# A change to a kernel

A Trainium2 kernel in raw Bass. Each change is traced through the code before it is run; then its result is given, and at the end why.

## The inputs

From the reference program:

~~~python
kernel_name = 'mk_seq_postln_d1_jaxref_r4_3b8f8a'
~~~

The reference program's inputs, by name, type and shape:

~~~text
L0_attn_hidden_states: float32 [8, 512, 512]
L0_attn_in_proj_w: float32 [2048, 512]
L0_attn_conv_w: float32 [1024, 4]
L0_attn_conv_b: float32 [1024]
L0_attn_x_proj_w: float32 [64, 1024]
L0_attn_dt_proj_w: float32 [1024, 32]
L0_attn_dt_proj_b: float32 [1024]
L0_attn_A_log: float32 [1024, 16]
L0_attn_D: float32 [1024]
L0_attn_out_proj_w: float32 [512, 1024]
L0_ffn_gate_w: float32 [8, 512]
L0_ffn_expert_w: float32 [8, 512, 512]
L0_ffn_expert_b: float32 [8, 512]
~~~

## The kernel

This version passes the check below. Parts that the changes do not touch are left out, as marked.

~~~python
from contextlib import ExitStack
import concourse.bass as bass
from concourse import mybir
ALU = mybir.AluOpType
ACT = mybir.ActivationFunctionType
F32 = mybir.dt.float32
U32 = mybir.dt.uint32
I32 = mybir.dt.int32
AX = mybir.AxisListType
P = 128
NB = 8
L = 512
DM = 512
DI = 2 * DM
NS = 16
RANK = DM // 16
TAPS = 4
NE = 8
TOP = 2
KD = DM // P
ND = DI // P
NT = L // P
KX = RANK + 2 * NS
HALF = DI // DM
EPS = 1e-5
TILES = (TOP * L + NE * (P - 1)) // P
FORI = 3
USES_BANK = ("z", "yT", "out", "x1T", "gate", "count", "rank", "wT", "bias", "xsT", "moe", "x", "xproj", "Ct", "yinit", "dt")
QUARTERS = ND // 2
STEPS = NS * QUARTERS
NH = HALF * NT
BANKS = 3
Z_SLOTS = 4
def each(name, n):
    return [(name, j) for j in range(n)]
def by_half(name):
    return [(name, h, t) for h in range(HALF) for t in range(NT)]
EPI = [("load_res",)] + by_half("out") + by_half("yT") + by_half("z") + [("ln1",), ("ln1x",)] + each("x1T", NT) \
    + [("gate",), ("count",), ("rank",), ("place",)] + each("scatter", NT) + [("load_E",), ("route",), ("wT",)] + each("xsT", TILES) \
    + each("bias", NT) + each("moe", TILES) + each("gather", NT) + each("combine", NT) + [("ln2",), ("ln2x",), ("store",)]
PRO = [("load_hx",)] + each("x", ND) + each("sig", ND) + [("load_hz",)] + each("xproj", 2) + [("Ct",)] + each("skip", ND) + each("yinit", ND) + each("dt", ND)
def needs(x):
    name, k = x[0], x[-1] if len(x) == 2 else 0
    i = x[1] * NT + x[2] if len(x) == 3 else None
    def half(name, i):
        return (name, i // NT, i % NT)
    if name == "z":
        return [(half("yT", i - Z_SLOTS), 0), (half("z", i - 1), 2 if i == NT else 0)]
    if name == "yT":
        return [(half("z", i), 3), (half("out", i - 4), 0)]
    if name == "out":
        return [(half("yT", i), 2), (half("out", i - 1), 2 if i == NT else 0)]
    return {
        "ln1": [(half("out", HALF * NT - 1), 1)], "ln1x": [(("ln1",), 3)], "x1T": [(("ln1x",), 1 + (k > 1))], "gate": [(("x1T", NT - 1), 2)],
        "count": [(("gate",), 3)], "rank": [(("count",), 0)], "place": [(("rank",), 1)], "scatter": [(("place",), 2 + (k == NT - 1))],
        "load_E": [(("place",), 1)], "route": [(("place",), 1)], "wT": [(("route",), 1)],
        "bias": [(("wT",), 2), (("scatter", NT - 1), 3), (("bias", k - 1), 3)] if name == "bias" else [],
        "xsT": [(("scatter", NT - 1), 3), (("xsT", k - 2), 2), (("moe", k - 4), 0)] if name == "xsT" else [],
        "moe": [(("xsT", k), 2), (("moe", k - 2), 2)] if name == "moe" else [],
        "gather": [(("moe", TILES - 1), 4)], "combine": [(("gather", NT - 1), 3 + k // 2)], "ln2": [(("combine", NT - 1), 0)],
        "ln2x": [(("ln2",), 2)], "store": [(("ln2x",), 0)],
        "load_hx": [(half("z", HALF * NT - 1), 0)], "load_hz_e": [(half("z", HALF * NT - 1), 0)],
        "x": [(("load_hx",), 3), (("x", k - 1), 1), (("x", k - 2), 3)] if name == "x" else [],
        "sig": [(("x", k), 4)], "load_hz": [(("x", ND - 1), 0)], "xproj": [(("sig", ND - 1), 4)], "Ct": [(("xproj", 1), 2)],
        "yinit": [(("skip", k), 2)] if name == "yinit" else [],
        "skip": [(("sig", ND - 2 + k), 5) if k < 2 else (("yinit", k - 2), 1)] if name == "skip" else [],
        "dt": [(("xproj", 1), 2), (("yinit", ND - 1), 1), (("dt", k - 1), 1), (("dt", k - 2), 3)] if name == "dt" else [],
    }.get(name, [])
SHARES = {"z": 4, "x": 4, "out": 4, "moe": 4, "xproj": 4}
COST = {"yT": 0.5, "x1T": 0.5, "xsT": 0.5, "yinit": 0.5, "gate": 0.4, "count": 0.1, "rank": 0.2, "Ct": 0.1}
ROOM = 4.2
LAG = {
    "act": {"sig": 0, "skip": 0, "gate": 2, "ln1": 2},
    "dve": {"x": 2, "z": 2, "ln1": 0, "ln1x": 0, "place": 0, "route": 0, "combine": 0, "ln2": 0, "ln2x": 0},
    "pool": {"sig": 2, "scatter": 0, "gather": 0, "dt": 4},
}
DEFAULT_LAG = {"sp": 0, "act": 1, "dve": 1, "pool": 1}
def plan(pieces):
    shares, through, waiting, over, at = [], {}, list(pieces), 0.0, 0
    while waiting:
        room, row = ROOM + min(over, 0.0), []
        ready = True
        while ready and room > 0:
            ready = [x for x in waiting if all(p not in pieces or (p in through and through[p] + d <= at) for p, d in needs(x))][:1]
            for x in ready:
                started = sum(1 for r in shares + [row] for y, _ in r if y == x)
                for share in range(started, SHARES.get(x[0], 1)):
                    if room <= 0:
                        break
                    if x[0] in USES_BANK:
                        row.append((x, share))
                        room -= COST.get(x[0], 1.0)
                else:
                    waiting.remove(x)
                    through[x] = at
                    continue
                waiting.remove(x)
                waiting.insert(0, x)
        over = room
        shares.append(row)
        at += 1
    return shares, through
class Segment:
    def __init__(self, pieces, blocks, next_blocks, steps=STEPS):
        self.shares, self.through = plan(pieces)
        self.steps = steps
        self.use = {x: k for k, x in enumerate(x for row in self.shares for x, share in row if share == 0)}
        self.blocks = blocks
        self.place = {x: (s, k) for s in range(2) for k, x in enumerate(blocks[s])}
        self.after = {x: (blocks[s] + next_blocks[s:s + 1])[k + 1:k + 2] for x, (s, k) in self.place.items()}
    def parts(self, engine):
        rows = [[] for _ in range(self.steps or 1)]
        if engine == "pe":
            parts = [(at, x) for at, row in enumerate(self.shares) for x in row]
        else:
            parts = sorted(((at + LAG.get(engine, {}).get(x[0], DEFAULT_LAG[engine]), x) for x, at in self.through.items()), key=lambda p: p[0])
        for at, x in parts:
            rows[min(len(rows) - 1, at)].append(x)
        return rows
def slots(*parts):
    return [sum([p[s] for p in parts], []) for s in range(2)]
W_ZO = [[("Wz", 0), ("Wz", 1)], [("Wo", 0), ("Wo", 1)]]
W_X = [[("Wx", 0)], [("Wx", 1)]]
W_E = [[("We", k) for k in range(1, TILES, 2)], [("We", k) for k in range(0, TILES, 2)]]
FIRST_X, FIRST_ZO = [("Wx", 0), ("Wx", 1)], [("Wz", 0), ("Wo", 0)]
LATE = each("skip", ND) + each("yinit", ND) + each("dt", ND)
FULL = EPI[:EPI.index(("xsT", 0))] + PRO[:PRO.index(LATE[0])] + EPI[EPI.index(("xsT", 0)):] + LATE
SEG_FIRST = Segment([x for x in PRO if x != ("load_hz",)], W_X, FIRST_X, 0)
SEG_PRO = Segment(PRO, W_X, FIRST_ZO)
SEG_FULL = Segment(FULL, slots(W_ZO, W_X, W_E), FIRST_ZO)
SEG_EPI = Segment(EPI + [("load_hz_e",)], slots(W_ZO, W_E), FIRST_ZO)
SEG_LAST = Segment(EPI, slots(W_ZO, W_E), [], 0)
PRO_USES, EPI_USES = len(SEG_PRO.use) // BANKS, len(SEG_EPI.use) // BANKS
PRO_W, EPI_W = [len(x) for x in SEG_PRO.blocks], [len(x) for x in SEG_EPI.blocks]
assert len(SEG_PRO.use) == BANKS * PRO_USES and len(SEG_EPI.use) == BANKS * EPI_USES
def block_of(piece):
    name = piece[0]
    if name == "z":
        return ("Wz", piece[1]), piece[2] == NT - 1
    if name == "out":
        return ("Wo", piece[1]), piece[2] == NT - 1
    if name == "moe":
        return ("We", piece[1]), True
    if name == "x":
        return ("Wx", piece[1] // KD), piece[1] % KD == KD - 1
    return None, False
LAST_READER = {block_of(x)[0]: x for x in PRO + EPI if block_of(x)[1]}
class When:
    def __init__(self, seg, b, odd, bank_base, w_base):
        self.seg, self.b, self.odd = seg, b, odd
        self.e, self.p = b - 1, b + 1
        self.bank_base, self.w_base = bank_base, w_base
    def bank(self, piece):
        k = self.seg.use[piece]
        return k % BANKS, self.bank_base + k // BANKS + 1
    def weights(self, block):
        s, k = self.seg.place[block]
        return s, self.w_base[s] + (k + 1)
def periods(engine, period, last):
    def w_base(pros, epis):
        return [pros * PRO_W[s] + epis * EPI_W[s] for s in range(2)]
# ... lines 162 to 171 left out
def build(nc, hid, hidT, w_inT, conv_w, conv_b, w_xT, w_dtT, dt_b, A_log, D, w_outT, gateT, w_expT, exp_b, ident_c, before_c, ramp_c, out):
    with ExitStack() as ctx:
        def sb(name, shape, dt=F32):
            return ctx.enter_context(nc.sbuf_tensor(name, shape, dt))
        def sem(name):
            return ctx.enter_context(nc.semaphore(name))
        def pair(name):
            return [sem(f"{name}{s}") for s in range(2)]
# ... lines 180 to 183 left out
        ident = sb("ident", [P, P])
        before = sb("before", [P, P])
# ... lines 186 to 189 left out
        dtb = sb("dtb", [P, ND])
        dskip = sb("dskip", [P, ND])
# ... lines 192 to 195 left out
        xpre = [sb(f"xpre{s}", [P, L + TAPS - 1]) for s in range(2)]
        rows = sb("rows", [KX + NE, L])
        xdbl, wTs = rows[0:KX, :], rows[KX:KX + NE, :]
        side = [sb(f"side{s}", [P, L]) for s in range(2)]
# ... lines 200 to 204 left out
        Ct = [sb(f"Ct{s}", [P, NT, NS]) for s in range(2)]
# ... lines 206 to 218 left out
        hits = sb("hits", [P, NT, NE])
        gap = sb("gap", [P, NT])
        eg = sb("eg", [P, NT])
        den = sb("den", [P, NT])
        mix = sb("mix", [P, NT, TOP])
        hit_w = sb("hit_w", [P, NT, TOP, NE])
        wt = sb("wt", [P, NT, NE])
        over = sb("over", [P, NE, NT])
        tiles = sb("tiles", [P, NE])
        end = sb("end", [P, NE])
        begin = sb("begin", [P, NE])
        row = sb("row", [P, NT, NE])
        hit_row = sb("hit_row", [P, NT, TOP, NE])
        place = sb("place", [P, NT, TOP], U32)
        past = sb("past", [1, TILES, NE])
        owner = sb("owner", [1, TILES])
        tile_expert = sb("tile_expert", [1, TILES], I32)
        ysb = [sb("ysb", [P, DM])[:, :], xpre[1][:, TAPS - 1:]]
        zy = [xpre[0][:, TAPS - 1:], xpre[1][:, TAPS - 1:], zs[0][:, :], zs[1][:, :]]
        dA = [ctx.enter_context(nc.psum_tensor(f"dA{s}", [P, L], F32)) for s in range(2)]
        hTp = [ctx.enter_context(nc.psum_tensor(f"hTp{s}", [P, DM], F32)) for s in range(3)]
        bank = [ctx.enter_context(nc.psum_tensor(f"bank{s}", [P, 512], F32)) for s in range(BANKS)]
        b_dram = nc.dram_tensor("b_scratch", (NB, NS, L), F32).ap()
        xs_dram = nc.dram_tensor("sorted_tokens", (TILES * P, DM), F32).ap()
        ys_dram = nc.dram_tensor("sorted_results", (TILES * P, DM), F32).ap()
        const_in = sem("const_in")
        negA_ready = sem("negA_ready")
        pads_ready = sem("pads_ready")
        w_loaded = pair("w_loaded")
        hidT_in = sem("hidT_in")
        res_in = sem("res_in")
        bank_full = [sem(f"bank_full{s}") for s in range(BANKS)]
        bank_taken = [sem(f"bank_taken{s}") for s in range(BANKS)]
        tap_done = sem("tap_done")
        conv_done = sem("conv_done")
        sig_step = sem("sig_step")
        x_ready = sem("x_ready")
        xd_ready = sem("xd_ready")
        b_stored = sem("b_stored")
        b_loaded = pair("b_loaded")
        sp_step = sem("sp_step")
        sp_ready = sem("sp_ready")
        delta_ready = sem("delta_ready")
        u_ready = sem("u_ready")
        exp_done = sem("exp_done")
# ... lines 264 to 290 left out
        seen, seen_sp, seen_pool = sem("seen"), sem("seen_sp"), sem("seen_pool")
        def tok(t):
            return slice(t * P, (t + 1) * P)
        def block_src(block):
            kind, h = block
            cols = slice(h * DM, (h + 1) * DM)
            if kind == "Wx":
                src = w_inT[:, cols]
            elif kind == "Wz":
                src = w_inT[:, DI + h * DM:DI + (h + 1) * DM]
            elif kind == "Wo":
                src = w_outT[cols, :]
            else:
                src = w_expT[h]
            return src.rearrange("(k p) n -> p k n", p=P)
        NCONST = 12
        def tile_slot(k):
            return k % 2, k // 2 + 1, (TILES + 1 - k % 2) // 2
        def choices(t):
            return tokT[:, t, :], (zs[0][:, :], zs[1][:, :], ysb[0], xpre[0][:, TAPS - 1:])[t]
        blk = ctx.enter_context(nc.Block())
        @blk.sync
        def _(sync):
# ... lines 314 to 324 left out
            sync.wait_ge(pads_ready, 5)
            sync.dma_start(xs_dram.rearrange("(k p) c -> p k c", p=P), ysb[0].unsqueeze(1).broadcast_to((P, TILES, DM))).then_inc(xs_zeroed, 16)
            def load_B(b, n):
                sync.dma_start(Bbc[n % 2][:, :], b_dram[b, n:n + 1, :].broadcast_to((P, L))).then_inc(b_loaded[n % 2], 16)
            def load_expert(w, k):
                sync.sem_inc(seen_sp, 1)
                e = sync.value_load(tile_expert[0:1, k:k + 1], min_val=0, max_val=NE - 1)
                s = w.weights(("We", k))[0]
                sync.dma_start(wslot[s][:, :, :], block_src(("We", e))).then_inc(w_loaded[s], 16)
            def load_tokens(k):
                s = k % 2
                sync.dma_start(zs[s][:, :], xs_dram[k * P:(k + 1) * P, :]).then_inc(xs_in[s], 16)
            def piece(w, x):
# ... lines 338 to 357 left out
                elif name == "store":
                    for t in range(NT):
                        sync.wait_ge(out_ready, w.e * NT + (t + 1))
                        sync.dma_start(out[w.e, tok(t), :], res[:, t, :]).then_inc(out_stored, 16)
                elif name == "load_E":
                    sync.wait_ge(owner_ready, w.e + 1)
# ... lines 364 to 396 left out
            def period(w):
                for step, pieces in enumerate(w.seg.parts("sp")):
                    n, q = step // QUARTERS, step % QUARTERS
                    if w.seg.steps and q == 0:
                        if not (w.seg is SEG_PRO and n == 0):
                            sync.wait_ge(dbu_done, w.b * (NS * ND) + n * ND)
                        if n + 1 < NS:
                            load_B(w.b, n + 1)
                        elif w.seg is not SEG_EPI:
                            load_B(w.p, 0)
                    for x in pieces:
                        piece(w, x)
                if w.seg is SEG_FIRST:
                    sync.wait_ge(b_stored, 16)
                    load_B(w.p, 0)
# ... lines 412 to 414 left out
        def _(pe):
            def accumulate(dst, lhs, rhs, n, share=None):
                for k in range(n) if share is None else range(n * share // 4, n * (share + 1) // 4):
                    mm = nc.tensor.matmul(dst, lhs(k), rhs(k), start=(k == 0), stop=(k == n - 1))
                return mm
            def state_part(G, n, i, first):
                g, t = i // NT, i % NT
                if t == 0:
                    pe.wait_ge(scan_done, G * ND + (g + 1) * KD)
                if not (first and n == 0 and i < 3):
                    pe.wait_ge(acc_done, G * NH + (i - 2 if i >= 3 else (-1, 0, -2)[i]))
                for j in range(KD):
                    mm = nc.tensor.transpose(hTp[i % 3][:, tok(j)], hst[n % 2][:, g * KD + j, tok(t)], ident[:, :])
                mm.then_inc(hT_done, 1)
            def piece(w, x, share):
                name = x[0]
                s, v = w.bank(x)
                ps = bank[s]
                if share == 0 and not (isinstance(v, int) and v == 1):
                    pe.wait_ge(bank_taken[s], v - 1)
                block, used_up = block_of(x)
                if block:
                    slot_w, loads = w.weights(block)
                    W = wslot[slot_w]
                    if share == 0:
                        pe.wait_ge(w_loaded[slot_w], loads * 16)
                if name == "x":
                    j = x[1]
                    if j == 0 and share == 0:
                        pe.wait_ge(hidT_in, 16 if w.seg is SEG_FIRST else w.p * 32)
                    mm = accumulate(ps[:, :], lambda k: W[:, k, tok(j % KD)], lambda k: hT[:, k, :], KD, share)
                elif name == "xproj":
                    c = slice(x[1] * (L // 2), (x[1] + 1) * (L // 2))
                    if share == 0:
                        pe.wait_ge(x_ready, w.p * ND + ND)
                    mm = accumulate(ps[0:KX, c], lambda k: w_x[:, k, :], lambda k: u[1 - w.odd][:, k, c], ND, share)
                elif name == "Ct":
                    sx, vx = w.bank(("xproj", 1))
                    pe.wait_ge(bank_taken[sx], vx)
                    for t in range(NT):
                        mm = nc.tensor.matmul(ps[:, t * NS:(t + 1) * NS], xdbl[0:KX, tok(t)], ident[0:KX, RANK + NS:KX], start=True, stop=True)
                elif name == "yinit":
                    j = x[1]
                    pe.wait_ge(xd_ready, w.p * ND + (j + 1))
                    for t in range(NT):
                        mm = nc.tensor.transpose(ps[:, tok(t)], side[j % 2][:, tok(t)], ident[:, :])
                elif name == "dt":
                    j = x[1]
                    mm = nc.tensor.matmul(ps[:, :], w_dt[:, j * P:(j + 1) * P], xdbl[0:RANK, :], start=True, stop=True)
                elif name == "z":
                    t = x[2]
                    if x[1] == 0 and t == 0 and share == 0:
                        pe.wait_ge(hidT_in, 2 * NB * 16 if w.seg is SEG_LAST else w.e * 32 + 48)
                    mm = accumulate(ps[:, :], lambda k: hT[:, k, tok(t)], lambda k: W[:, k, :], KD, share)
                elif name == "yT":
                    h, t = x[1], x[2]
                    pe.wait_ge(yg_done, w.e * (HALF * NT) + (h * NT + t + 1))
                    for k in range(KD):
                        mm = nc.tensor.transpose(ps[:, tok(k)], zy[t][:, tok(k)], ident[:, :])
                elif name == "out":
                    h, t = x[1], x[2]
                    sy, vy = w.bank(("yT", h, t))
                    if share == 0:
                        pe.wait_ge(bank_taken[sy], vy)
                    mm = accumulate(ps[:, :], lambda k: tokT[:, k, tok(t)], lambda k: W[:, k, :], KD, share)
                elif name == "x1T":
                    t = x[1]
                    pe.wait_ge(x1_ready, w.e * NT + (t + 1))
                    for k in range(KD):
                        mm = nc.tensor.transpose(ps[:, tok(k)], res[:, t, tok(k)], ident[:, :])
                elif name == "gate":
                    for t in (NT - 2, NT - 1):
                        sy, vy = w.bank(("x1T", t))
                        pe.wait_ge(bank_taken[sy], vy)
                    for t in range(NT):
                        mm = accumulate(ps[:, t * NE:(t + 1) * NE], lambda k: tokT[:, k, tok(t)], lambda k: gate[:, k, :], KD)
# ... lines 491 to 494 left out
                elif name == "bias":
                    t = x[1]
                    sy, vy = w.bank(("wT",))
                    pe.wait_ge(bank_taken[sy], vy)
                    mm = nc.tensor.matmul(ps[:, :], wTs[:, tok(t)], expb, start=True, stop=True)
                elif name == "count":
# ... lines 501 to 520 left out
                if share == SHARES.get(name, 1) - 1:
                    mm.then_inc(bank_full[s], 1)
            def period(w):
                first = w.seg is SEG_PRO
                for step, pieces in enumerate(w.seg.parts("pe")):
                    n, q = step // QUARTERS, step % QUARTERS
                    m = n if q == 3 else n - 1
                    parts = (2 * ((q + 1) % QUARTERS), 2 * ((q + 1) % QUARTERS) + 1)
                    if not w.seg.steps or (first and m < 0):
                        parts = ()
                    for i in parts[:1]:
                        state_part(w.b * NS + m, m % NS, i, first)
                    for x, share in pieces:
                        piece(w, x, share)
                    for i in parts[1:]:
                        state_part(w.b * NS + m, m % NS, i, first)
            def last(w):
                for i in range(2, NH):
                    state_part(NB * NS - 1, NS - 1, i, False)
                period(w)
# ... lines 541 to 544 left out
        def _(act):
            nc.scalar.preload_act_table_set("natural_log_exp_and_others")
            act.wait_ge(const_in, 16 * NCONST)
            nc.scalar.activation(negA[:, :, :], negA[:, :, :], ACT.Exp).then_inc(negA_ready, 1)
            act.wait_ge(negA_ready, 2)
            act.wait_ge(pads_ready, 3)
            def rsqrt(w, base):
                act.wait_ge(mv_ready, w.e * (2 * NT) + (base + 1) * NT)
                nc.scalar.activation(lnv[:, :], mv[:, :, 1], ACT.Ln, bias=eps[:, 0:1]).then_inc(lnv_ready, 1)
                act.wait_ge(lnv_ready, w.e * 2 + (base + 1))
                nc.scalar.activation(rstd[:, :], lnv[:, :], ACT.Exp, scale=-0.5).then_inc(rstd_ready, 1)
            def piece(w, x):
                name = x[0]
# ... lines 558 to 561 left out
                if name == "x":
                    j = x[1]
                    if not (w.seg is SEG_FIRST and j < 2):
                        act.wait_ge(conv_done, w.p * ND + (j - 1))
                    nc.scalar.activation(u[1 - w.odd][:, j, :], ps[:, :], ACT.Identity, bias=cb[:, j:j + 1], scale=cw[:, j, TAPS - 1:TAPS])
                    nc.scalar.activation(xpre[j % 2][:, TAPS - 1:], ps[:, :], ACT.Copy).then_inc(bank_taken[s], 1)
                elif name == "sig":
                    j, base = x[1], w.p * (3 * ND) + 3 * x[1]
                    a = side[j % 2][:, :]
                    if not (w.seg is SEG_FIRST and j < 2):
                        act.wait_ge(x_ready, w.p * ND + (j - 1))
                    act.wait_ge(conv_done, w.p * ND + (j + 1))
                    nc.scalar.activation(a, u[1 - w.odd][:, j, :], ACT.Exp, scale=-1.0).then_inc(sig_step, 1)
                    act.wait_ge(sig_step, base + 1)
                    nc.scalar.activation(a, a, ACT.Ln, bias=1.0).then_inc(sig_step, 1)
                    act.wait_ge(sig_step, base + 2)
                    nc.scalar.activation(a, a, ACT.Exp, scale=-1.0).then_inc(sig_step, 1)
                elif name == "xproj":
                    c = slice(x[1] * (L // 2), (x[1] + 1) * (L // 2))
                    if not (isinstance(w.p, int) and w.p == 0):
                        act.wait_ge(b_stored, w.p * 16)
                    nc.scalar.activation(xdbl[:, c], ps[0:KX, c], ACT.Copy).then_inc(bank_taken[s], 1)
                elif name == "yinit":
                    j = x[1]
                    if w.seg is SEG_FULL:
                        act.wait_ge(yg_done, w.e * (HALF * NT) + HALF * NT)
                    nc.scalar.activation(y[1 - w.odd][:, :, j * P:(j + 1) * P], ps[:, :].rearrange("p (t d) -> p t d", t=NT),
                                         ACT.Copy).then_inc(bank_taken[s], 1)
                elif name == "skip":
                    j = x[1]
                    act.wait_ge(x_ready, w.p * ND + ND)
                    if j > 1:
                        sy, vy = w.bank(("yinit", j - 2))
                        act.wait_ge(bank_full[sy], vy)
                    nc.scalar.activation(side[j % 2][:, :], u[1 - w.odd][:, j, :], ACT.Copy, scale=dskip[:, j:j + 1]).then_inc(xd_ready, 1)
                elif name == "dt":
                    j, a = x[1], side[x[1] % 2]
                    if not (isinstance(w.p, int) and w.p == 0 and j < 2):
                        act.wait_ge(delta_ready, w.p * ND + (j - 1))
                    nc.scalar.activation(a[:, :], ps[:, :], ACT.Abs, bias=dtb[:, j:j + 1]).then_inc(sp_step, 1)
                    nc.scalar.activation(delta[1 - w.odd][:, j, :], ps[:, :], ACT.Relu, bias=dtb[:, j:j + 1]).then_inc(bank_taken[s], 1)
                    act.wait_ge(sp_step, w.p * (2 * ND) + (2 * j + 1))
                    nc.scalar.activation(a[:, :], a[:, :], ACT.Exp, scale=-1.0).then_inc(sp_step, 1)
                    act.wait_ge(sp_step, w.p * (2 * ND) + (2 * j + 2))
                    nc.scalar.activation(a[:, :], a[:, :], ACT.Ln, bias=1.0).then_inc(sp_ready, 1)
                elif name == "z":
                    i = x[1] * NT + x[2]
                    if i == 0:
                        act.wait_ge(combined, w.e * (TOP * NT) + 1)
                    if i > 1:
                        act.wait_ge(yg_done, w.e * (HALF * NT) + (i - 1))
                    base = w.e * (2 * HALF * NT) + 2 * i
                    a = side[i % 2][:, :]
                    nc.scalar.activation(zy[i % Z_SLOTS], ps[:, :], ACT.Copy)
                    nc.scalar.activation(a, ps[:, :], ACT.Exp, scale=-1.0).then_inc(bank_taken[s], 1)
                    act.wait_ge(bank_taken[s], v)
                    nc.scalar.activation(a, a, ACT.Ln, bias=1.0).then_inc(zsig_step, 1)
                    act.wait_ge(zsig_step, base + 1)
                    nc.scalar.activation(a, a, ACT.Exp, scale=-1.0).then_inc(zsig_step, 1)
                elif name in ("yT", "x1T", "xsT"):
                    t = x[-1] % NT
                    nc.scalar.activation(tokT[:, :, tok(t)], ps[:, :].rearrange("p (k t) -> p k t", k=KD), ACT.Copy).then_inc(bank_taken[s], 1)
                elif name == "ln1":
                    rsqrt(w, 0)
                elif name == "ln2":
                    rsqrt(w, 1)
                elif name == "gate":
                    act.wait_ge(gap_ready, w.e + 1)
                    nc.scalar.activation(eg[:, :], gap[:, :], ACT.Exp).then_inc(eg_ready, 1)
                elif name == "moe":
                    slot, come, tiles_in = tile_slot(x[1])
                    if come > 1:
                        act.wait_ge(ys_stored[slot], w.e * (16 * tiles_in) + 16 * (come - 1))
                    nc.scalar.activation(ysb[slot], ps[:, :], ACT.Copy).then_inc(bank_taken[s], 1)
                elif name == "wT":
                    nc.scalar.activation(wTs, ps[0:NE, :], ACT.Copy).then_inc(bank_taken[s], 1)
            def period(w):
                for step, pieces in enumerate(w.seg.parts("act")):
                    n, q = step // QUARTERS, step % QUARTERS
                    if w.seg.steps:
                        for j in (2 * q, 2 * q + 1):
                            if n == 0:
                                act.wait_ge(u_ready, w.b * ND + (j + 1))
                            if not (w.seg is SEG_PRO and n == 0 and j < 2):
                                act.wait_ge(scan_done, w.b * (NS * ND) + (n * ND + j - 1))
                            nc.scalar.activation(dA[j % 2][:, :], delta[w.odd][:, j, :], ACT.Exp, scale=negA[:, j, n:n + 1]).then_inc(exp_done, 1)
                    for x in pieces:
                        piece(w, x)
            periods(act, period, period)
        @blk.gpsimd
        def _(pool):
            def piece(w, x):
                if x[0] == "scatter":
# ... lines 655 to 658 left out
                    for c in range(TOP):
                        nc.gpsimd.indirect_dma_start(xs_dram[:, :], bass.IndirectOffsetOnAxis(ap=place[:, t, c:c + 1], axis=0),
                                                     res[:, t, :], None).then_inc(scattered, 16)
                elif x[0] == "gather":
                    t = x[1]
                    if t == 0:
                        for k in range(2):
                            slot, _, tiles_in = tile_slot(k)
                            pool.wait_ge(ys_stored[slot], w.e * (16 * tiles_in) + 16 * tiles_in)
                            pool.sem_inc(seen_pool, 1)
                    for c in range(TOP):
                        nc.gpsimd.indirect_dma_start(choices(t)[c], None, ys_dram[:, :],
                                                     bass.IndirectOffsetOnAxis(ap=place[:, t, c:c + 1], axis=0)).then_inc(gathered, 16)
                elif x[0] == "sig":
                    j, x_j = x[1], u[1 - w.odd][:, x[1], :]
                    pool.wait_ge(sig_step, w.p * (3 * ND) + 3 * (j + 1))
                    nc.gpsimd.tensor_tensor(x_j, x_j, side[j % 2][:, :], ALU.mult).then_inc(x_ready, 1)
                elif x[0] == "dt":
                    delta_of(w, x[1])
            def delta_of(w, j):
                d, x_j = delta[1 - w.odd][:, j, :], u[1 - w.odd][:, j, :]
                pool.wait_ge(sp_ready, w.p * ND + (j + 1))
                nc.gpsimd.tensor_tensor(d, d, side[j % 2][:, :], ALU.add).then_inc(delta_ready, 1)
                pool.wait_ge(delta_ready, w.p * ND + (j + 1))
                nc.gpsimd.tensor_tensor(x_j, d, x_j, ALU.mult).then_inc(u_ready, 1)
            def period(w):
                for step, pieces in enumerate(w.seg.parts("pool")):
                    n, q = step // QUARTERS, step % QUARTERS
                    if w.seg.steps:
                        if q == 0:
                            pool.wait_ge(b_loaded[n % 2], w.b * (16 * NS // 2) + 16 * (n // 2 + 1))
                        for j in (2 * q, 2 * q + 1):
                            if n == 0:
                                pool.wait_ge(u_ready, w.b * ND + (j + 1))
                            if not (w.seg is SEG_PRO and n == 0 and j < 4):
                                pool.wait_ge(scan_done, w.b * (NS * ND) + (n * ND + j - 3))
                            nc.gpsimd.tensor_tensor(dbu[j % 4][:, :], u[w.odd][:, j, :], Bbc[n % 2][:, :], ALU.mult).then_inc(dbu_done, 1)
                    for x in pieces:
                        piece(w, x)
            pool.wait_ge(xs_zeroed, 16)
            periods(pool, period, period)
        @blk.vector
        def _(dve):
            for s in range(2):
                nc.vector.memset(xpre[s][:, 0:TAPS - 1], 0.0).then_inc(pads_ready, 1)
            dve.sem_inc(combined, 1)
            nc.vector.memset(eps[:, :], EPS).then_inc(pads_ready, 1)
            nc.vector.memset(ysb[0], 0.0).then_inc(pads_ready, 1)
            nc.vector.memset(ones[:, :], 1.0).then_inc(pads_ready, 1)
            dve.wait_ge(negA_ready, 1)
            nc.vector.tensor_scalar(negA[:, :, :], negA[:, :, :], -1.0, None, ALU.mult).then_inc(negA_ready, 1)
            def state_part(G, n, i, odd, first):
                g, t = i // NT, i % NT
                y_part = y[odd][:, t, g * DM:(g + 1) * DM]
                dve.wait_ge(hT_done, G * NH + (i + 1))
                if not (first and n == 0):
                    dve.wait_ge(acc_done, G * NH + (i + 1 - NH))
                nc.vector.scalar_tensor_tensor(y_part, hTp[i % 3][:, :], Ct[odd][:, t, n:n + 1], y_part, ALU.mult, ALU.add).then_inc(acc_done, 1)
            ROUTE_STEPS = 2 * NT + 12
            def norm(w, base, t):
                dve.wait_ge(rstd_ready, w.e * 2 + (base + 1))
                return nc.vector.tensor_scalar(res[:, t, :], res[:, t, :], mv[:, t, 0:1], rstd[:, t:t + 1], ALU.subtract, ALU.mult)
            def stats(w, base, t):
                nc.vector.bn_stats(st[:, t, :], res[:, t, :]).then_inc(st_done, 1)
            def aggregate(w, base):
                for t in range(NT):
                    dve.wait_ge(st_done, w.e * (2 * NT) + (base * NT + t + 1))
                    dve.sem_inc(seen, 1)
                    nc.vector.bn_aggr(mv[:, t, :], st[:, t, :]).then_inc(mv_ready, 1)
            def piece(w, x):
# ... lines 729 to 733 left out
                if name == "x":
# ... lines 735 to 737 left out
                    for k in range(TAPS - 1):
# ... lines 739 to 741 left out
                        tap = nc.vector.scalar_tensor_tensor(x_j, xpre[j % 2][:, k:k + L], cw[:, j, k:k + 1], x_j, ALU.mult, ALU.add)
                        tap.then_inc(conv_done if k == TAPS - 2 else tap_done, 1)
                elif name == "Ct":
                    nc.vector.tensor_copy(Ct[1 - w.odd][:, :, :], ps[:, 0:NT * NS].rearrange("p (t n) -> p t n", t=NT)).then_inc(bank_taken[s], 1)
                elif name == "z":
                    h, t = x[1], x[2]
# ... lines 748 to 750 left out
                    dve.wait_ge(acc_done, w.e * (NS * NH) + ((NS - 1) * NH + h * NT + t + 1))
                    nc.vector.tensor_tensor(zy[t], zy[t], y[1 - w.odd][:, t, h * DM:(h + 1) * DM], ALU.mult).then_inc(zy_done, 1)
                    dve.wait_ge(zy_done, i + 1)
                    dve.wait_ge(zsig_step, i * 2 + 2)
                    nc.vector.tensor_tensor(zy[t], zy[t], side[t % 2][:, :], ALU.mult).then_inc(yg_done, 1)
                elif name == "out":
                    h, t = x[1], x[2]
                    if h == 0 and t == 0:
                        dve.wait_ge(res_in, w.e * 16 + 16)
                    if h:
                        so, vo = w.bank(("out", 0, t))
                        dve.wait_ge(bank_taken[so], vo)
                    nc.vector.tensor_tensor(res[:, t, :], ps[:, :], res[:, t, :], ALU.add).then_inc(bank_taken[s], 1)
                    if h:
                        dve.wait_ge(bank_taken[s], v)
# ... lines 766 to 771 left out
                elif name == "gate":
# ... lines 773 to 788 left out
                    dve.wait_ge(route_step, base + (2 * NT + 2))
                    nc.vector.tensor_tensor(hits[:, :, :], hit[:, :, 0, :], hit[:, :, 1, :], ALU.add).then_inc(hits_ready, 1)
                elif name == "place":
                    base = w.e * ROUTE_STEPS + (2 * NT + 2)
# ... lines 793 to 796 left out
                    dve.wait_ge(bank_taken[sc], vc)
                    nc.vector.tensor_reduce(tiles[:, :], over[:, :, :], AX.X, ALU.add).then_inc(route_step, 1)
                    dve.wait_ge(route_step, base + 1)
                    nc.vector.tensor_tensor_scan(end[:, :], ones[:, 0:NE], tiles[:, :], 0.0, ALU.mult, ALU.add).then_inc(route_step, 1)
                    dve.wait_ge(route_step, base + 2)
                    nc.vector.tensor_tensor(begin[:, :], end[:, :], tiles[:, :], ALU.subtract).then_inc(route_step, 1)
                    nc.vector.tensor_tensor(past[:, :, :], ramp[0:1, 0:TILES].unsqueeze(2).broadcast_to((1, TILES, NE)),
                                            end[0:1, :].unsqueeze(1).broadcast_to((1, TILES, NE)), ALU.is_ge).then_inc(route_step, 1)
                    sr, vr = w.bank(("rank",))
                    dve.wait_ge(bank_full[sr], vr)
                    dve.wait_ge(route_step, base + 3)
                    nc.vector.scalar_tensor_tensor(row[:, :, :], begin[:, :].unsqueeze(1).broadcast_to((P, NT, NE)), float(P),
                                                   bank[sr][:, 0:NT * NE].rearrange("p (t e) -> p t e", t=NT), ALU.mult, ALU.add).then_inc(bank_taken[sr], 1)
                    dve.wait_ge(route_step, base + 4)
                    nc.vector.tensor_reduce(owner[:, :], past[:, :, :], AX.X, ALU.add).then_inc(route_step, 1)
                    dve.wait_ge(bank_taken[sr], vr)
                    nc.vector.tensor_tensor(hit_row[:, :, :, :], hit[:, :, :, :], row[:, :, :].unsqueeze(2).broadcast_to((P, NT, TOP, NE)),
                                            ALU.mult).then_inc(route_step, 1)
                    dve.wait_ge(route_step, base + 5)
                    nc.vector.tensor_scalar(tile_expert[:, :], owner[:, :], float(NE - 1), None, ALU.min).then_inc(owner_ready, 1)
                    dve.wait_ge(route_step, base + 6)
                    with nc.allow_low_precision(reason="whole numbers below 2 ** 24"):
                        nc.vector.tensor_reduce(place[:, :, :], hit_row[:, :, :, :], AX.X, ALU.add).then_inc(place_ready, 1)
                elif name == "route":
                    base = w.e * ROUTE_STEPS + (2 * NT + 8)
                    dve.wait_ge(eg_ready, w.e + 1)
                    nc.vector.tensor_scalar(den[:, :], eg[:, :], 1.0, None, ALU.add).then_inc(route_step, 1)
                    dve.wait_ge(route_step, base + 1)
                    nc.vector.reciprocal(mix[:, :, 0], den[:, :]).then_inc(route_step, 1)
# ... lines 826 to 830 left out
                    dve.wait_ge(route_step, base + 4)
                    nc.vector.tensor_tensor(wt[:, :, :], hit_w[:, :, 0, :], hit_w[:, :, 1, :], ALU.add).then_inc(wt_ready, 1)
                elif name == "bias":
                    t = x[1]
                    dve.wait_ge(scattered, w.e * (16 * TOP * NT) + 16 * TOP * NT)
                    nc.vector.tensor_tensor(res[:, t, :], ps[:, :], res[:, t, :], ALU.add).then_inc(bank_taken[s], 1)
                elif name == "combine":
                    t = x[1]
# ... lines 839 to 841 left out
                    for c in range(TOP):
                        if c:
                            dve.wait_ge(combined, w.e * (TOP * NT) + (TOP * t + c + 1))
                        nc.vector.scalar_tensor_tensor(res[:, t, :], choices(t)[c], mix[:, t, c:c + 1], res[:, t, :],
                                                       ALU.mult, ALU.add).then_inc(combined, 1)
                    dve.wait_ge(combined, w.e * (TOP * NT) + (TOP * (t + 1) + 1))
                    stats(w, 1, t)
# ... lines 849 to 853 left out
            def period(w):
                first = w.seg is SEG_PRO
                for step, pieces in enumerate(w.seg.parts("dve")):
                    n, q = step // QUARTERS, step % QUARTERS
                    done = n * NH + 2 * q - (NH - 1)
                    def add_part(k):
                        if w.seg.steps and not (first and k < 0):
                            state_part(w.b * NS + k // NH, k // NH % NS, k % NH, w.odd if k >= 0 else 1 - w.odd, first)
                    add_part(done)
                    for j in (2 * q, 2 * q + 1) if w.seg.steps else ():
                        tile = n * ND + j + 1
                        dve.wait_ge(exp_done, w.b * (NS * ND) + tile)
                        dve.wait_ge(dbu_done, w.b * (NS * ND) + tile)
                        if not (first and n < 2):
                            dve.wait_ge(hT_done, w.b * (NS * NH) + ((n - 2) * NH + (j // KD + 1) * NT))
                        nc.vector.tensor_tensor_scan(hst[n % 2][:, j, :], dA[j % 2][:, :], dbu[j % 4][:, :], 0.0, ALU.mult, ALU.add).then_inc(scan_done, 1)
                    add_part(done + 1)
                    for x in pieces:
                        piece(w, x)
            def last(w):
                for i in range(1, NH):
                    state_part(NB * NS - 1, NS - 1, i, 1, False)
                period(w)
            periods(dve, period, last)
def kernel(**inputs):
# ... lines 879 to 881 left out
    def arr(name):
        return np.asarray(inputs[name])
    hid = arr("L0_attn_hidden_states")
    arrays = {
# ... lines 886 to 901 left out
        "ramp_c": np.tile(np.concatenate([np.arange(2 * NE), P * np.arange(NT)]).astype(np.float32), (P, 1)),
# ... lines 903 to 905 left out
    args = [nc.dram_tensor(f"in_{k}", v.shape, mybir.dt.from_np(v.dtype), kind="ExternalInput").ap() for k, v in arrays.items()]
    out = nc.dram_tensor("out", hid.shape, F32, kind="ExternalOutput").ap()
# ... lines 908 to 911 left out
~~~

## The check

Each version is built for the chip and then run in the instruction-level simulator with its race detector on. The run must end, and the outputs must be finite and agree with the reference within bounds. A version can fail by a data race, a semaphore race, a deadlock, NaN or inf, wrong values, a read of memory that it has not written, or a refusal by the build. The simulator fills memory that was never written with NaN and refuses most reads of bytes that still belong to an earlier tile.

## Change 1, to the kernel above

~~~diff
--- before.py
+++ after.py
@@ -57,21 +57,21 @@
         "bias": [(("wT",), 2), (("scatter", NT - 1), 3), (("bias", k - 1), 3)] if name == "bias" else [],
         "xsT": [(("scatter", NT - 1), 3), (("xsT", k - 2), 2), (("moe", k - 4), 0)] if name == "xsT" else [],
         "moe": [(("xsT", k), 2), (("moe", k - 2), 2)] if name == "moe" else [],
-        "gather": [(("moe", TILES - 1), 4)], "combine": [(("gather", NT - 1), 3 + k // 2)], "ln2": [(("combine", NT - 1), 0)],
+        "gather": [(("moe", TILES - 1), 3)], "combine": [(("gather", NT - 1), 2 + k // 2)], "ln2": [(("combine", NT - 1), 0)],
         "ln2x": [(("ln2",), 2)], "store": [(("ln2x",), 0)],
         "load_hx": [(half("z", HALF * NT - 1), 0)], "load_hz_e": [(half("z", HALF * NT - 1), 0)],
         "x": [(("load_hx",), 3), (("x", k - 1), 1), (("x", k - 2), 3)] if name == "x" else [],
-        "sig": [(("x", k), 4)], "load_hz": [(("x", ND - 1), 0)], "xproj": [(("sig", ND - 1), 4)], "Ct": [(("xproj", 1), 2)],
-        "yinit": [(("skip", k), 2)] if name == "yinit" else [],
-        "skip": [(("sig", ND - 2 + k), 5) if k < 2 else (("yinit", k - 2), 1)] if name == "skip" else [],
+        "sig": [(("x", k), 3)], "load_hz": [(("x", ND - 1), 0)], "xproj": [(("sig", ND - 1), 4)], "Ct": [(("xproj", 1), 2)],
+        "yinit": [(("skip", k), 1)] if name == "yinit" else [],
+        "skip": [(("sig", ND - 1), 4) if k < 3 else (("yinit", k - 3), 1)] if name == "skip" else [],
         "dt": [(("xproj", 1), 2), (("yinit", ND - 1), 1), (("dt", k - 1), 1), (("dt", k - 2), 3)] if name == "dt" else [],
     }.get(name, [])
 SHARES = {"z": 4, "x": 4, "out": 4, "moe": 4, "xproj": 4}
 COST = {"yT": 0.5, "x1T": 0.5, "xsT": 0.5, "yinit": 0.5, "gate": 0.4, "count": 0.1, "rank": 0.2, "Ct": 0.1}
-ROOM = 4.2
+ROOM = 4.9
 LAG = {
     "act": {"sig": 0, "skip": 0, "gate": 2, "ln1": 2},
-    "dve": {"x": 2, "z": 2, "ln1": 0, "ln1x": 0, "place": 0, "route": 0, "combine": 0, "ln2": 0, "ln2x": 0},
+    "dve": {"x": 1, "z": 2, "ln1": 0, "ln1x": 0, "place": 0, "route": 0, "combine": 0, "ln2": 0, "ln2x": 0},
     "pool": {"sig": 2, "scatter": 0, "gather": 0, "dt": 4},
 }
 DEFAULT_LAG = {"sp": 0, "act": 1, "dve": 1, "pool": 1}
@@ -123,8 +123,7 @@
 W_X = [[("Wx", 0)], [("Wx", 1)]]
 W_E = [[("We", k) for k in range(1, TILES, 2)], [("We", k) for k in range(0, TILES, 2)]]
 FIRST_X, FIRST_ZO = [("Wx", 0), ("Wx", 1)], [("Wz", 0), ("Wo", 0)]
-LATE = each("skip", ND) + each("yinit", ND) + each("dt", ND)
-FULL = EPI[:EPI.index(("xsT", 0))] + PRO[:PRO.index(LATE[0])] + EPI[EPI.index(("xsT", 0)):] + LATE
+FULL = EPI[:EPI.index(("xsT", 0))] + PRO + EPI[EPI.index(("xsT", 0)):]
 SEG_FIRST = Segment([x for x in PRO if x != ("load_hz",)], W_X, FIRST_X, 0)
 SEG_PRO = Segment(PRO, W_X, FIRST_ZO)
 SEG_FULL = Segment(FULL, slots(W_ZO, W_X, W_E), FIRST_ZO)
@@ -234,6 +233,7 @@
         owner = sb("owner", [1, TILES])
         tile_expert = sb("tile_expert", [1, TILES], I32)
         ysb = [sb("ysb", [P, DM])[:, :], xpre[1][:, TAPS - 1:]]
+        third = [side[0][:, :], side[1][:, :], xpre[0][:, TAPS - 1:]]
         zy = [xpre[0][:, TAPS - 1:], xpre[1][:, TAPS - 1:], zs[0][:, :], zs[1][:, :]]
         dA = [ctx.enter_context(nc.psum_tensor(f"dA{s}", [P, L], F32)) for s in range(2)]
         hTp = [ctx.enter_context(nc.psum_tensor(f"hTp{s}", [P, DM], F32)) for s in range(3)]
@@ -457,7 +457,7 @@
                     j = x[1]
                     pe.wait_ge(xd_ready, w.p * ND + (j + 1))
                     for t in range(NT):
-                        mm = nc.tensor.transpose(ps[:, tok(t)], side[j % 2][:, tok(t)], ident[:, :])
+                        mm = nc.tensor.transpose(ps[:, tok(t)], third[j % 3][:, tok(t)], ident[:, :])
                 elif name == "dt":
                     j = x[1]
                     mm = nc.tensor.matmul(ps[:, :], w_dt[:, j * P:(j + 1) * P], xdbl[0:RANK, :], start=True, stop=True)
@@ -590,20 +590,20 @@
                 elif name == "skip":
                     j = x[1]
                     act.wait_ge(x_ready, w.p * ND + ND)
-                    if j > 1:
-                        sy, vy = w.bank(("yinit", j - 2))
+                    if j > 2:
+                        sy, vy = w.bank(("yinit", j - 3))
                         act.wait_ge(bank_full[sy], vy)
-                    nc.scalar.activation(side[j % 2][:, :], u[1 - w.odd][:, j, :], ACT.Copy, scale=dskip[:, j:j + 1]).then_inc(xd_ready, 1)
+                    nc.scalar.activation(third[j % 3], u[1 - w.odd][:, j, :], ACT.Copy, scale=dskip[:, j:j + 1]).then_inc(xd_ready, 1)
                 elif name == "dt":
-                    j, a = x[1], side[x[1] % 2]
-                    if not (isinstance(w.p, int) and w.p == 0 and j < 2):
-                        act.wait_ge(delta_ready, w.p * ND + (j - 1))
-                    nc.scalar.activation(a[:, :], ps[:, :], ACT.Abs, bias=dtb[:, j:j + 1]).then_inc(sp_step, 1)
+                    j, a = x[1], third[x[1] % 3]
+                    if not (w.seg is SEG_FIRST and j < 3):
+                        act.wait_ge(delta_ready, w.p * ND + (j - 2))
+                    nc.scalar.activation(a, ps[:, :], ACT.Abs, bias=dtb[:, j:j + 1]).then_inc(sp_step, 1)
                     nc.scalar.activation(delta[1 - w.odd][:, j, :], ps[:, :], ACT.Relu, bias=dtb[:, j:j + 1]).then_inc(bank_taken[s], 1)
                     act.wait_ge(sp_step, w.p * (2 * ND) + (2 * j + 1))
-                    nc.scalar.activation(a[:, :], a[:, :], ACT.Exp, scale=-1.0).then_inc(sp_step, 1)
+                    nc.scalar.activation(a, a, ACT.Exp, scale=-1.0).then_inc(sp_step, 1)
                     act.wait_ge(sp_step, w.p * (2 * ND) + (2 * j + 2))
-                    nc.scalar.activation(a[:, :], a[:, :], ACT.Ln, bias=1.0).then_inc(sp_ready, 1)
+                    nc.scalar.activation(a, a, ACT.Ln, bias=1.0).then_inc(sp_ready, 1)
                 elif name == "z":
                     i = x[1] * NT + x[2]
                     if i == 0:
@@ -678,7 +678,7 @@
             def delta_of(w, j):
                 d, x_j = delta[1 - w.odd][:, j, :], u[1 - w.odd][:, j, :]
                 pool.wait_ge(sp_ready, w.p * ND + (j + 1))
-                nc.gpsimd.tensor_tensor(d, d, side[j % 2][:, :], ALU.add).then_inc(delta_ready, 1)
+                nc.gpsimd.tensor_tensor(d, d, third[j % 3], ALU.add).then_inc(delta_ready, 1)
                 pool.wait_ge(delta_ready, w.p * ND + (j + 1))
                 nc.gpsimd.tensor_tensor(x_j, d, x_j, ALU.mult).then_inc(u_ready, 1)
             def period(w):
~~~

### Trace

1. The hunks, in order.
 - `needs`: gather after moe 14 goes +4→+3, combine `3 + k//2`→`2 + k//2`, sig +4→+3, yinit +2→+1. Skip is grouped by three, with need `(yinit, k-3)`.
 - `ROOM` 4.2→4.9, and DVE lag of x 2→1.
 - `FULL`: all of PRO now stands before `("xsT", 0)`, and `LATE` goes.
 - New list `third` = side[0], side[1], xpre[0][:, 3:]. No allocation.
 - yinit (PE), skip and dt (ACT) and `delta_of` (Pool) use `third[j % 3]`. Skip waits for `bank_full` of yinit j-3, and dt for `delta_ready` j-2. The guard becomes `w.seg is SEG_FIRST and j < 3`.

2. Names and legality. xpre[0] is [128, 515] fp32, so the slice is [128, 512], the shape of side. `zy` and `choices` already hold the same slice. The Pool add has two SBUF inputs from partition 0 and no PSUM. Pad columns 0:3 stay outside the slice, so the conv padding survives.

3. Skip's writes. j=0..7 use buffers 0,1,2,0,1,2,0,1. Before j=0, `act.wait_ge(x_ready, w.p * ND + ND)` covers all eight Pool sig multiplies. Those follow the ACT sig steps, which waited for `conv_done` up to 8, so conv 6 has finished reading xpre[0]. For j=3, `bank_full` of yinit 0 orders the transpose out of buffer 0; for j=7, yinit 4 orders buffer 1.

4. dt's writes. dt 0, 1, 2 overwrite buffers last read by yinit 6, 7, 5. The plan puts dt after yinit 7, and the Trainium skill's TensorE page says matmuls complete in program order, so the full dt bank covers the transposes. That needs ACT's bank wait, which sits in omitted lines of `piece`. For j=3, `delta_ready` at 8p+1 means add 0 is done; for j=5, 8p+3 means add 2; for j=7, 8p+5 means add 4. Each is the last reader of its buffer. For p=0 the guard skips only values of zero or less.

5. The plan of SEG_FULL by hand, with room 4.9 and debt carried.
 - z: 0,1,2,3,6,9,10,11. yT: 3,4,5,8,9,12,13,14. out: 5,7,8,10,12,14,16,17.
 - load_hx 11. x: 15,17,18,20,21,23,24,26. sig 7 at 29.
 - ln1 18, ln1x 21, gate 25, count and rank 28, place 29, load_E 30, scatter 3 at 32.
 - xproj 33 and 34, skip 0-2 at 34, yinit 0-2 at 35, skip 3-5 at 36, yinit 3-5 at 37, skip 6-7 at 38, yinit 6-7 at 39.
 - dt: 40,41,43,44,46,47,49,50. moe 0 at 38, moe 1 at 39, moe 2 at 40. The +2 chain puts moe 14 at 52 or later.
 Some rows end at about zero room; a float rounding shifts one share only.

6. Can gather 3 write xpre[0] while dt 5 still uses it? The first gather is at 55 or later on Pool (lag 0). dt 5 is at 47, so Pool does it at step 51; dt 7 is at 54. In `delta_of`, Pool waits for `delta_ready` after the add, so the read of xpre[0] is complete before the gather DMA is issued. The order holds by four rows.

7. Does a moe come before the x pieces, which would deadlock on weights or overwrite xpre[1]? Slot 1 holds Wo0, Wo1, Wx1, We0. x 7 ends at 26, load_E is at 30, moe 0 starts at 37. ACT's moe 1 writes ysb[1] = xpre[1] at step 40, and sig 7 at 29 has waited for conv 7. No clash.

8. Other users of xpre[0]. In the next period z 0 on ACT (row 1) writes zy[0] and side[0]. Before it, `combined` at 8e+1 covers the old combine. Row 1's first exp waits for a scan of the new period, hence for `dbu_done`, issued by Pool after its dt pieces and after each waited delta. In that same period x 0 is at step 15, far later. From SEG_FIRST to SEG_PRO, x 0 is planned at 3 and ACT writes xpre[0] in row 4. Rows 0 to 3 waited `u_ready` up to 8, which includes batch 0's dt 5. SEG_EPI and SEG_LAST have no third user.

9. Do more pieces per row block the three banks? DVE row s+1 opens with a state part whose transpose PE issues at the end of row s (index 2s-5 on both sides). So a DVE-drained bank must not be reused within its own row.
 - Row 35: yinit 0,1,2, xsT 0,1, bias 0. The reused banks belong to yinits, which ACT drains in row 36, and ACT row 36 needs only scans of DVE row 35. bias 0 is last.
 - Row 36: Ct; its bank returns as yinit 5 in row 37, after DVE row 37 could start.
 - Row 38: bias 1, moe 1; the reuse is yinit 7 in row 39. Row 41: bias 2, xsT 6, moe 3; the reuse is in row 42. Row 44: bias 3, moe 5; the reuse is moe 6 in row 45.
 - Row 5: out 0, yT 2, z 4; the reuse is out 1 in row 6. Row 14: out 5, yT 7, x 0; the reuse is out 6 in row 15.
 No row closes the cycle.

10. ACT order in row 36: is skip 3 before the drain of yinit 0? The sort is stable over completion order, so yinit 0-2 (done 35) come before skip 3 (36). The same holds in SEG_FIRST's single row, where skip 0-2 at 21 come before xproj 1's drain at 22; skip waits only for `x_ready`, so nothing turns back on PE.

11. Lag changes. DVE x in row x+1 waits for ACT's row x+1, which needs scans of DVE row x only. sig j on ACT at x+3 follows conv at x+1. sig 4 (24) needs Pool sig 2 (23), sig 7 (29) needs Pool sig 5 (28). dt 7 on ACT (51) needs Pool dt 4 (50). For skip 0 on ACT (34), Pool sig 7 is at 31.

12. Shorter gather and combine. Pool still waits for all `ys_stored`, so all moe copies and stores have ended. SP's stores wait for ACT one row on, well before load_B is next needed. Combine falls at about 57 to 60 and store at about 62, inside 64 rows. The dependence counts are semaphore-held; only stalls can grow.

13. Counts. SEG_PRO has 8+2+1+8+8 = 27 bank uses = 3·9, so the assertion holds. Piece sets are unchanged, and waits keep their per-period increments.

14. Weighing. No fault was found. The riskiest new access is Pool's read of xpre[0] in dt 5 against gather 3; `pool.wait_ge(delta_ready, w.p * ND + (j + 1))` in `delta_of`, earlier in Pool order, closes it. The leftover doubt is in the omitted SP and DVE waits and the hand-run plan. The forecast is a pass.

Verdict before the run: it passes the check (chance of passing: 84 in 100).

### Result

The version deadlocked.

~~~text
DeadlockException: Deadlock detected!
simulate(): machine quiescent with 7 timeline(s) still parked — deadlock:
  Core 0: PE waits for ACT, ACT waits for PE.
  The program has branches, so an instruction said to be still to come may never run.
  Core 0: PE is stuck at I-20432 (FusedRegOps, just before kernel.py:418): bank_taken0 (Sem110) is 34 and must be >= 35. ACT I-8681 (Activation, kernel.py:616) adds 1 on each pass of its loop, and ACT is stuck in that loop at I-9334; 105 more instructions would add to it.
  Core 0: ACT is stuck at I-9334 (Activation, kernel.py:635): bank_full0 (Sem107) is 35 and must be >= 36. PE I-2857 (Matmult, kernel.py:418) adds 1 on each pass of its loop, and PE is stuck in that loop at I-20432; 105 more instructions would add to it.
  Core 0: DVE is stuck at I-16011 (RegisterAlu, just before kernel.py:716): hT_done (Sem128) is 197 and must be >= 198. PE I-2836 (Matmult, kernel.py:427) adds 1 on each pass of its loop, and PE is stuck in that loop at I-20432; 389 more instructions would add to it.
  Core 0: PL is stuck at I-12286 (TensorTensor, kernel.py:695): scan_done (Sem127) is 204 and must be >= 205. DVE I-14628 (TensorScalarPtr, kernel.py:869) adds 1 on each pass of its loop, and DVE is stuck in that loop at I-16011; 383 more instructions would add to it.
  Core 0: SP is stuck at I-325 (EventSemaphore, just before kernel.py:331): bank_full0 (Sem107) is 35 and must be >= 36. PE I-2857 (Matmult, kernel.py:418) adds 1 on each pass of its loop, and PE is stuck in that loop at I-20432; 105 more instructions would add to it.
~~~

## Trying a fix

Step 9 placed `Ct` wrongly. `hT_done` 198 is part 69, opened by DVE row 38 and issued by PE at the end of row 37. `bank_taken0` 35 is use 48 of `SEG_FULL` and `bank_full0` 36 is use 51. Recounting `plan` with `ROOM` 4.9 and the moved PRO pieces gives `xproj` 1 and `bias` 0 in row 35, `yinit` 0 to 2 in row 36, then `Ct` (48), `xsT` 2, `xsT` 3 and `moe` 0 (51) in row 37. PE therefore waits for DVE to empty `Ct`, while DVE waits for the transpose behind `moe` 0. ACT waits for `moe` 0. The planner must not reuse a DVE-drained bank in the row that fills it. Moving only `Ct` to row 36 or 38 puts a `yinit` third after it, so the rule belongs in `plan`, where it also covers `out` and `bias`.

~~~diff
--- before.py
+++ after.py
@@ -76,11 +76,18 @@
 }
 DEFAULT_LAG = {"sp": 0, "act": 1, "dve": 1, "pool": 1}
+DVE_TAKES = ("out", "gate", "count", "rank", "Ct", "bias")
 def plan(pieces):
     shares, through, waiting, over, at = [], {}, list(pieces), 0.0, 0
+    used = []
+    def bank_open(x):
+        if x[0] not in USES_BANK or len(used) < BANKS:
+            return True
+        before = used[-BANKS]
+        return before[0] not in DVE_TAKES or through.get(before) != at
     while waiting:
         room, row = ROOM + min(over, 0.0), []
         ready = True
         while ready and room > 0:
-            ready = [x for x in waiting if all(p not in pieces or (p in through and through[p] + d <= at) for p, d in needs(x))][:1]
+            ready = [x for x in waiting if bank_open(x) and all(p not in pieces or (p in through and through[p] + d <= at) for p, d in needs(x))][:1]
             for x in ready:
                 started = sum(1 for r in shares + [row] for y, _ in r if y == x)
@@ -90,4 +97,6 @@
                     if x[0] in USES_BANK:
                         row.append((x, share))
+                        if share == 0:
+                            used.append(x)
                         room -= COST.get(x[0], 1.0)
                 else:
~~~

Row 37 now ends after `xsT` 3, and `moe` 0 starts in row 38, after the transpose that DVE needs. Recounted by hand, rows 0 to 36 of `SEG_FULL` stay as they were, `dt` 7 falls in row 51, `moe` 14 in 56 and the gathers in 59. `ln2x` and `store` reach 64 and are clamped into the last row, which looks harmless. Bank counts do not change. The remaining doubt is a race or wait in left-out lines that the deadlock hid. Chance of passing: 80 in 100.

The patched version passed the check.

The run confirms that the planner rule removes the deadlock and shows no second fault in the patched schedule; the patched version was not run on a chip. It cures the fault, since PE no longer asks for a bank whose drain waits on the same row's end. It gives up some packing, such as `moe` 0 beside `Ct`. `gate` and `count` in `DVE_TAKES` rest on left-out drains. The rule also binds `SEG_FIRST` and `SEG_LAST`, where no state parts need it.

## Why change 1 failed

The rule that decides the case comes from the code's order. In `period`, PE issues `state_part` for `parts[1:]` only after all pieces of its row, and DVE's first `add_part` of the next row waits for it before DVE drains anything there. A bank drained by DVE must therefore not be reused in the row that fills it. `plan` never asked this; before the change, the schedule that it produced kept such pairs apart.

ACT sorts by completion row, so an undrained use that ACT owned would have come before the moe copy at which it stuck. "PE waits for ACT" names another incrementer of that semaphore. The engines truly wait on each other, so a chip would hang too (not run).

The trace in hindsight. Step 9 stated the right rule, "a DVE-drained bank must not be reused within its own row", then cleared it on a plan that does not match the run. It listed rows 35, 36, 38, 41, 44, 5 and 14 and never listed row 37, where PE stopped.

Step 5 put the end of moe 0 at 38, but all four of its shares fit in row 37, where step 7 itself has it start. Its remark that "a float rounding shifts one share only" is false too: row 9 has a remainder just above zero, so z 6 ends in row 9, not 10, and later rows change; x 0 ends at 16 and xproj 1 at 35. Row numbers that later steps take from this plan are off as well: skip 0 and yinit 0, given as 34 and 35 in steps 9 to 11, fall in rows 35 and 36. A full table from `plan`, with row, index modulo 3 and draining engine, would have exposed the pair.

Step 14 treated the hand-run plan as leftover doubt, though the verdict depended on it. Step 12's "only stalls can grow" did not follow either: denser rows can close a cycle.

To carry over. When a change alters room, needs or order in a static scheduler with rotating PSUM banks, tabulate every row's bank uses and drains. Check that no bank is reused in the row that fills it when its drain comes after a wait on the end of that same row.
